# A change to a kernel

A Trainium2 kernel in raw Bass. Each change is traced through the code before it is run; then its result is given, and at the end why.

## The inputs

From the reference program:

~~~python
kernel_name = 'mk_decoder_postln_d1_seqx_r4_3a9f37'
~~~

The reference program's inputs, by name, type and shape:

~~~text
x: float32 [4, 512, 512]
ctx_2048: float32 [4, 512, 512]
L0_attn_Wq: float32 [512, 512]
L0_attn_Wkv_down: float32 [512, 128]
L0_attn_Wk_up: float32 [128, 512]
L0_attn_Wv_up: float32 [128, 512]
L0_xattn_W_qkv: float32 [1536, 512]
L0_xattn_W_o: float32 [512, 512]
L0_xattn_beta_q: float32 []
L0_xattn_beta_k: float32 []
L0_xattn_gate: float32 []
L0_xattn_log_tau: float32 []
L0_ffn_Wg: float32 [8, 512, 512]
L0_ffn_Wu: float32 [8, 512, 512]
L0_ffn_Wd: float32 [8, 512, 512]
L0_ffn_Ga: float32 [2, 512, 64]
L0_ffn_Gb: float32 [2, 64, 512]
L0_ffn_Ua: float32 [2, 512, 64]
L0_ffn_Ub: float32 [2, 64, 512]
L0_ffn_Da: float32 [2, 512, 64]
L0_ffn_Db: float32 [2, 64, 512]
L0_ffn_Wr: float32 [512, 8]
L0_ffn_temperature: float32 [1]
~~~

## The kernel

This version passes the check below. Parts that the changes do not touch are left out, as marked.

~~~python
import math
from contextlib import ExitStack
import numpy as np
import concourse.bass as bass
from concourse import mybir
from concourse.alu_op_type import AluOpType as ALU
ACT = mybir.ActivationFunctionType
AX = mybir.AxisListType.X
F32 = mybir.dt.float32
F16 = mybir.dt.float16
BF16 = mybir.dt.bfloat16
P = 128
B, S, D = 4, 512, 512
H, HD, NOPE = 16, 32, 8
ROPE = HD - NOPE
LAT = 128
E, F, R = 8, 512, 64
NL = 2
TOPK = 54
TT = S // P
DT = D // P
FT = F // P
N = B * S
NT = N // P
EPS = 1e-5
NEG = -1.0e30
SX = 16.0
SW = 64.0
SQ = 4.0
SV = 16.0
SP = 1024.0
SM = 16.0
SNM = 64.0
G = 4
TRI = sum((i + 1) * P for i in range(TT))
OFF = {4: 0, 3: 512, 1: 896, 2: 1024}
A_NEXT = ("xT", "c", "row", "rope", "rhi", "rlo", "v", "q0", "k0", "bqn", "maxn", "mTn")
A_KIND = {"mTn": "mT"}
A_PER = {"xT": DT, "c": 1, "row": 2 * TT, "v": TT, "q0": TT, "k0": TT, "q1": TT, "k1": TT, "mT": H // G, "pv": H}
A_BANK = {"xT": (6, 7, 6, 7),
# ... lines 41 to 50 left out
def steps(text):
    return [(k, int(i)) for k, i in (word.split(".") for word in text.split())]
A_PE = steps("""
    xT.0 xT.1 bk.0 bq.5 q1.0 k1.0 xT.2 xT.3 bk.1 q1.1 bq.6 k1.1 row.0 q1.2 bk.2 k1.2 c.0 pv.0 bq.7
    q1.3 row.1 bk.3 k1.3 row.2 mT.1 bq.8 pv.1 v.0 row.3 bk.4 bq.9 pv.2 row.4 bq.10 v.1 pv.3 bq.11 bk.5 v.2
    row.5 bq.12 row.6 bk.6 mT.2 pv.4 bq.13 row.7 bk.7 q0.0 bq.14 k0.0 pv.5 bk.8 q0.1 pv.6 k0.1 bk.9
    q0.2 bq.15 pv.7 k0.2 bk.10 pv.8 q0.3 k0.3 bk.11 mT.3 pv.9 bqn.0 bk.12 pv.10 bqn.1 bk.13 pv.11 bk.14
    pv.12 bqn.2 bk.15 pv.13 bqn.3 v.3 pv.14 mTn.0 bqn.4 pv.15
""")
A_ACT = steps("""
    xT.0 xT.1 exp.0 k1.0 xT.2 xT.3 exp.1 hi.0 k1.1 hi.1 row.0 k1.2 exp.2 c.0 pv.0 hi.2 row.1 k1.3 rhi.0 exp.3 row.2 rhi.1 pv.1
    row.3 v.0 exp.4 rhi.2 hi.4 pv.2 row.4 rhi.3 v.1 ln.0 pv.3 v.2 row.5 exp.5 rhi.4 hi.5 row.6 rhi.5 exp.6 pv.4
    hi.6 row.7 exp.7 rhi.6 k0.0 pv.5 exp.8 pv.6 k0.1 hi.8 rhi.7 exp.9 pv.7 k0.2 hi.9 exp.10 pv.8 hi.10 k0.3 exp.11 pv.9
    exp.12 pv.10 hi.12 exp.13 pv.11 hi.13 exp.14 pv.12 hi.14 exp.15 pv.13 v.3 pv.14 pv.15
""")
A_DVE = steps("""
    xT.0 xT.1 q1.0 max.5 xT.2 xT.3 q1.1 res.0 lo.0 q1.2 max.6 res.1 c.0 q1.3
    max.7 res.2 mT.1 rlo.0 max.8 rlo.1 v.0 max.9 rlo.2 res.3 max.10 v.1 lo.4 rlo.3 max.11 v.2
    ln.0 max.12 rlo.4 mT.2 max.13 lo.6 q0.0 rlo.5 max.14 q0.1 comb.0 q0.2 max.15
    lo.8 rlo.6 rlo.7 q0.3 mT.3 maxn.0 comb.1 lo.12 maxn.1 comb.2 maxn.2
    lo.14 maxn.3 v.3 mTn.0 maxn.4 comb.3
""")
A_POOL = steps("""
    rope.0 lo.1 rope.1 lo.2 rope.2 rope.3 rope.4 rope.5 lo.5 rope.6 rope.7 lo.9
    lo.10 lo.13
""")
A_START_PE = steps("""
    xT.0 xT.1 xT.2 xT.3 turn.0 turn.1 row.0 c.0 row.1 fold.0 row.2 v.0 row.3 turn.2 fold.1 row.4 v.1 turn.3 fold.2 v.2
    row.5 turn.4 fold.3 row.6 turn.5 fold.4 row.7 fold.5
""")
A_START_ACT = steps("""
    fold.0 fold.1 row.0 c.0 row.1 rhi.0 row.2 rhi.1 row.3 v.0 fold.2 rhi.2 row.4 rhi.3 v.1 fold.3 v.2 row.5 rhi.4 fold.4
    row.6 rhi.5 fold.5 row.7 rhi.6 rhi.7 k0.0 k0.1 k0.2 k0.3 v.3
""")
A_START_DVE = steps("""
    half.0 half.1 c.0 rlo.0 rlo.1 fold.0 v.0 rlo.2 half.2 fold.1 v.1 rlo.3 half.3 fold.2 v.2 rlo.4 half.4 fold.3 rlo.5
    half.5 fold.4 fold.5 q0.0 q0.1 q0.2 rlo.6 rlo.7 q0.3 maxn.0 maxn.1 maxn.2
    maxn.3 v.3 mTn.0 maxn.4
""")
LOW_DVE = (0, 4, 6, 8, 12, 14)
LOW_POOL = (1, 2, 5, 9, 10, 13)
HALVED = sorted(LOW_DVE + LOW_POOL)
def next_part(seq, kinds):
    return [u for u in seq if u[0] in kinds]
def own_part(seq, kinds):
    return [u for u in seq if u[0] not in kinds]
A_FIN = [("res", t) for t in range(TT)] + [("ln", 0)]
def _four(kind, *ts):
    return [(kind, t) for t in ts or range(4)]
B_BODY_PE = steps("""
    aT.0 aT.1 cT.0 cT.1 xT.0 cT.2 cT.3 out.0 xT.1 A.0 A.1 A.2 A.3 aT.2 out.1 aT.3 out.2 out.3 sc.0 xT.2 sc.1
    xT.3 CW.0 sc.2 CW.1 x2.0 x2.1 x2.2 CW.2 sc.3 CW.3 x2.3
""")
B_BODY_ACT = steps("""
    aT.0 cT.0 cT.1 cT.2 cT.3 A.0 top.2 aT.1 A.1 xT.0 top.3 A.2 aT.2 aT.3 xT.1 A.3 ln.0 sc.0 sc.1 xT.2 xT.3 x2.0
    x2.1 first.0 CW.0 sc.2 CW.1 first.1 x2.2 CW.2 CW.3 x2.3 sc.3
""")
B_THIRD_ACT = steps("""
# ... lines 109 to 111 left out
B_LAST_ACT = steps("""
    aT.0 ws.0 aT.1 xs.1 w.0 top.2 top.3 ws.1 aT.2 aT.3 w.1 ws.2 w.2 ln.0 ws.3 x2.0 x2.1 x2.2 x2.3 w.3
""")
B_BODY_DVE = steps("""
    aT.0 top.2 aT.1 norm.0 aT.2 norm.1 aT.3 xT.0 norm.2 norm.3 xT.1 ln.0 xT.2 xT.3 first.0 x2.0 x2.1 x2.2 x2.3
""")
B_BODY_POOL = steps("""
    cT.0 cT.1 cT.2 cT.3 A.0 A.1 A.2 A.3 CW.0 CW.1 CW.2 CW.3
""")
B_FIRST = [(k, t) for k in ("cT", "A", "wo") for t in range(4)]
B_FIRST += [("xT", 0), ("xT", 1), ("sc", 0), ("xT", 2), ("sc", 1), ("xT", 3), ("sc", 2), ("sc", 3), ("first", 0), ("first", 1)]
B_FIRST += [("CW", t) for t in range(4)]
B_LAST = steps("""
    aT.0 aT.1 out.0 out.1 top.2 top.3 norm.0 aT.2 aT.3 norm.1 out.2 out.3 norm.2 norm.3 ln.0 x2.0 x2.1 x2.2 x2.3
""")
B_BANK = {"aT": (3, 0, 2, 3),
# ... lines 128 to 135 left out
COPIED = {"cT": (0, 1, 0, 1), "A": (2, 3, 2, 3), "CW": (0, 1, 0, 1)}
B_NEXT = ("wo", "cT", "A", "CW", "xT", "sc")
def bank_before(bank, seq, n, earlier):
    at = lambda u: bank[u[0]][u[1]] if u[0] in bank else None
    for m in range(n - 1, -1, -1):
        if at(seq[m]) == at(seq[n]):
            return seq[m], False
    for u in reversed(earlier):
        if at(u) == at(seq[n]):
            return u, True
    return None, False
PAIRS = B // 2
UNITS = E * PAIRS
def rounds():
    yield "in", 0, 0
    yield "in", 0, 1
    for n in range(1, UNITS):
        yield "in", n, 0
        yield "out", n - 1, None
        yield "in", n, 1
    yield "out", UNITS - 1, None
C_ROUNDS = list(rounds())
C_AT = {u: r for r, u in enumerate(C_ROUNDS)}
STEPS = [(m, x) for m in (1, 5, 6, 2, 7, 3, 4) for x in range(2)]
STEP = {s: k for k, s in enumerate(STEPS)}
COPIES = [(name, x) for name in ("D", "s5", "s2", "C") for x in range(2)]
COPY = {c: k for k, c in enumerate(COPIES)}
BANK = {"A": 0, "D": 2, "E": 4, "C": 6}
PART = {1: "A", 5: "E", 6: "A", 2: "D", 7: "A", 3: "E", 4: "C"}
W_BLK = {1: 0, 2: 1, 4: 2, 5: 3, 6: 4, 7: 5, 3: 6}
X_BLK = {1: 0, 2: 1, 3: 3, 5: 4, 7: 5, 6: 6, 4: 7}
M_BLK = {1: 0, 2: 1, 4: 2, 5: 3, 6: 4, 7: 5, 3: 6}
D_BLK = {1: 0, 2: 1, 3: 2, 5: 3, 6: 4, 7: 5, 4: 6}
SLICES = [(e, m, f) for e in range(E) for m, f in ((0, 0), (1, 0), (0, 1), (1, 1), (2, 0), (2, 1))]
SLICE_AT = {u: q for q, u in enumerate(SLICES)}
EARLY = 4
MID_ORDER = ("m11", "m22", "S3", "S1", "S2", "m21", "S4")
MID_BLK = {"m11": 0, "m21": 1, "m22": 2, "S1": 3, "S2": 4, "S3": 5, "S4": 6}
GOLDEN_CENTER = 1.0 / math.e
GOLDEN_LOWER = 0.5 - math.log(4.0 / 3.0)
GOLDEN_UPPER = 0.5
class Chain:
    def __init__(self, eng, sem, base=0):
        self.eng, self.sem, self.base, self.n = eng, sem, base, 0
    def link(self, ins, wait=None):
        self.n += 1
        ins.then_inc(self.sem, 1)
        (wait or self.eng.wait_ge)(self.sem, self.base + self.n)
    def step(self, ins):
        self.n += 1
        ins.then_inc(self.sem, 1)
    def passed(self, wait=None):
        (wait or self.eng.wait_ge)(self.sem, self.base + self.n)
def decoder(nc, a):
    ctx = ExitStack()
    def sem(name):
        return ctx.enter_context(nc.semaphore(name))
    def sb(stack, name, shape, dt=F32):
        return stack.enter_context(nc.sbuf_tensor(name, shape, dt))
    with ctx:
        banks = ctx.enter_context(nc.psum_tensor("banks", [P, 8, 512], F32))
        max_ps = banks[:, 0:3, :].rearrange("p b n -> p (b n)")
        st_ps = banks[:, 3:6, :].rearrange("p b n -> p (b n)")
# ... lines 199 to 201 left out
        identb = sb(ctx, "identb", [P, P], BF16)
# ... lines 203 to 230 left out
        qcT = sb(sa, "qcT", [P, H, S], F16)
        kcT = sb(sa, "kcT", [P, H, S], F16)
# ... lines 233 to 239 left out
        nmf = sb(sa, "nmf", [P, TT, G])
        mask_qk = sb(sa, "mask_qk", [P, P], BF16)
# ... lines 242 to 296 left out
        w_fold = nc.dram_tensor("w_fold", (2, 3, D, F), F32, kind="Internal").ap()
# ... lines 298 to 300 left out
        own_rows = sem("own_rows")
# ... lines 302 to 311 left out
        roped = sem("roped")
# ... lines 313 to 315 left out
        max_done = sem("max_done")
# ... lines 317 to 388 left out
        y_stored = sem("y_stored")
        def a_bank(u):
            return banks[:, A_BANK[u[0]][u[1]], :]
        def a_count(b, u):
            return b * A_PER[A_KIND.get(u[0], u[0])] + (u[1] + 1)
        def a_upto(b, u):
            return b * A_PER[A_KIND.get(u[0], u[0])] + (u[1] + 1 + FREE)
        def place(i):
            return i % G * G + i // G
        def wait_low(eng, b, i):
            if i in LOW_DVE:
                eng.wait_ge(p_lo_dve, b * len(LOW_DVE) + (LOW_DVE.index(i) + 1 + FREE))
            elif i in LOW_POOL:
                eng.wait_ge(p_lo_pool, b * len(LOW_POOL) + (LOW_POOL.index(i) + 1 + FREE))
        def b_bank(u):
            return banks[:, B_BANK[u[0]][u[1]], :]
        def count(b, u):
            return b * 4 + (u[1] + 1)
        def upto(b, u):
            return b * 4 + (u[1] + 1 + FREE)
        def after(r, m, x):
            return r * len(STEPS) + STEP[m, x] + 1
        def copied(r, name, x):
            return r * len(COPIES) + COPY[name, x] + 1
        def c_bank(name, x):
            return BANK[name] + x
# ... lines 415 to 427 left out
        def wait_slice(eng, q):
            if q < EARLY:
                eng.wait_ge(w_early, 3 * (q + 1))
            else:
                eng.wait_ge(w_late, 3 * (q - EARLY + 1))
        def x_blocks(b, half, cols):
            first = 2 * (b % 2)
            return xc[:, b // 2, half, first:first + 2, :, cols].rearrange("p b k n -> p (b k) n")
        def wait_spare(eng, r, k):
            if r == 0:
                return
            kind, n, f = C_ROUNDS[r - 1]
            if kind == "in":
                v = 2 * n + f
                eng.wait_ge(mid_step, 8 * v + (2, 5, 3, 5)[k])
                if k == 1:
                    eng.wait_ge(mid_lo, 7 * v + 2)
            else:
                eng.wait_ge(out_step, 16 * n + (6, 8, 10, 12)[k])
        def wait_mid(eng, n, name):
            eng.wait_ge(mid_lo, 7 * (2 * n + 1) + MID_ORDER.index(name) + 1)
        def mid_value(name):
            if name in ("m11", "m21"):
                return {"m11": m11, "m21": m21}[name][:, :]
            return s5[1] if name == "m22" else msum[:, ("S1", "S2", "S3", "S4").index(name)]
        def slice_parts(q):
            e, m, f = SLICES[q]
            if m < 2:
                raw = stage[:, q % 2].rearrange("p (b k h n) -> p h b k n", b=2, k=2, h=2)
                sums = wsum[:, :, :].rearrange("p b (k n) -> p b k n", k=2)
                return [(w16[m][:, f, 1, 0:2], w16[m][:, f, 0, 0:2], raw[:, 0]),
                        (w16[m][:, f, 1, 2], w16[m][:, f, 0, 2], raw[:, 1, 1]),
                        (w16[m][:, f, 1, 3:7], w16[m][:, f, 0, 3:7], sums)]
            raw = stage[:, q % 2].rearrange("p (h n) -> p h n", h=2)
            return [(wd16[:, 1, 0:2, f], wd16[:, 0, 0:2, f], raw[:, :, 0:256]),
                    (wd16[:, 1, 2, f], wd16[:, 0, 2, f], raw[:, 1, 256:512]),
                    (wd16[:, 1, 3:7, f], wd16[:, 0, 3:7, f], wsum[:, :, :])]
        K3 = 3 * HD
        LORA = [("Ga", "Gb"), ("Ua", "Ub"), ("Da", "Db")]
        WN = ["Wg", "Wu", "Wd"]
        block = ctx.enter_context(nc.Block())
        @block.sync
        def _(sp):
            def load_x(dst, b, done):
                sp.dma_start(dst[:, :, :], a["x"][b].rearrange("(t p) d -> p t d", p=P)).then_inc(done, 16)
# ... lines 473 to 490 left out
            sp.dma_start(temp[:, 0:1], a["temperature"].partition_broadcast(P)).then_inc(s_loaded, 16)
            def move_values(b, half):
                dst, src = (v[:, :, :, :].rearrange("p (j g) t n -> p j g (t n)", j=G)[:, :, 2 * half:2 * half + 2] for v in (vcat, vnext))
                sp.wait_ge(a_ready["pv"], a_upto(b - 1, ("pv", half * 8 + 7)))
                sp.dma_start(dst, src).then_inc(v_moved[half], 16)
            sp.wait_ge(a_ready["xT"], a_upto(0, ("xT", DT - 1)))
            load_x(x_in, 1, x_loaded)
            def store_fold(n):
                sp.wait_ge(lora_added, 4 * (n + 1))
                sp.dma_start(w_fold[n // 3, n % 3].rearrange("(t p) n -> p t n", p=P), w_raw[n])\
                    .then_inc(fold_stored if n else cat_stored, 16)
            store_fold(0)
            sp.wait_ge(cat_stored, 16)
            sp.wait_ge(a_drained["v"], a_upto(0, ("v", TT - 1)))
            move_values(0, 0)
            move_values(0, 1)
            for n in (5, 4, 1, 2, 3):
                store_fold(n)
            sp.wait_ge(fold_stored, 5 * 16)
            sp.wait_ge(res_read, FREE)
            load_x(x_res, 0, res_loaded)
            with sp.Fori(1, B - 1) as b:
                sp.wait_ge(a_ready["xT"], a_upto(b, ("xT", DT - 1)))
                load_x(x_in, b + 1, x_loaded)
                sp.wait_ge(a_drained["v"], a_upto(b, ("v", TT - 1)))
                move_values(b, 0)
                move_values(b, 1)
# ... lines 518 to 522 left out
            def load_x1(b):
                sp.dma_start(x1row[:, :, :], resid[:, bass.ds(b * TT, TT), :]).then_inc(x1_fetched, 16)
            def load_context(b):
                sp.dma_start(c_raw[:, :, :], a["ctx"][b].rearrange("(t p) d -> p t d", p=P)).then_inc(ctx_loaded, 16)
            for k in ("q1", "k1"):
                sp.wait_ge(a_ready[k], a_upto(B - 1, (k, TT - 1)))
            for half in range(2):
                sp.wait_ge(v_moved[half], B * 16 + FREE)
            sp.dma_start(raw_q[:, :, :], a["W_qkv"][0:D].rearrange("(t p) n -> p t n", p=P)).then_inc(bq_loaded, 16)
            load_context(0)
# ... lines 533 to 544 left out
            def load_slice(q):
                e, m, f = SLICES[q]
                src = w_fold[e, m] if e < NL else a[WN[m]][e]
                if m < 2:
                    src = src.rearrange("(t p) (h i n) -> i p t h n", p=P, h=2, i=2)[f]
                    dst = stage[:, q % 2].rearrange("p (t h n) -> p t h n", t=4, h=2)
                else:
                    src = src.rearrange("(h i p) n -> i p h n", h=2, i=2)[f]
                    dst = stage[:, q % 2].rearrange("p (h n) -> p h n", h=2)
                for h in range(2):
                    to, of = (dst[:, :, h], src[:, :, h]) if m < 2 else (dst[:, h], src[:, h])
                    sp.dma_start(to, of).then_inc(slice_loaded[q % 2], 16)
# ... lines 557 to 571 left out
        def _(pool):
            for s in [max_done, st_ready, exp_done, p_lo_pool, p_lo_dve, roped, cat_lo, nm_ready, v_moved[0], v_moved[1], comb_done, res_read,
                      att_ready, x2_kept] + \
                    [d[k] for d in (a_ready, a_drained) for k in A_PER] + [d[k] for d in (b_ready, b_drained) for k in B_BANK] + \
                    [b_low[k] for k in COPIED]:
                pool.sem_inc(s, FREE)
            for t in (identf, ident16, identb):
                pool.memset(t[:, :], 0.0).then_inc(consts, 1)
            pool.memset(mask_qk[:, :], 0.0).then_inc(consts, 1)
            pool.memset(mask_kq[:, :], 0.0).then_inc(consts, 1)
            pool.memset(eps[:, :], EPS).then_inc(consts, 1)
# ... lines 583 to 585 left out
            pool.memset(vnext_whole[:, :, :, HD:HD + 1], 1.0).then_inc(consts, 1)
            pool.wait_ge(consts, 10)
            for t in (identf, ident16, identb):
                pool.affine_select(out=t[:, :], in_=t[:, :], compare_op=ALU.not_equal, fill=1.0, base=0,
                                   pattern=[[-1, P]], channel_multiplier=1).then_inc(consts, 1)
            pool.affine_select(out=mask_qk[:, :], in_=mask_qk[:, :], compare_op=ALU.is_ge, fill=NEG, base=0,
                               pattern=[[-1, P]], channel_multiplier=1).then_inc(consts, 1)
            pool.affine_select(out=mask_kq[:, :], in_=mask_kq[:, :], compare_op=ALU.is_ge, fill=NEG, base=0,
                               pattern=[[1, P]], channel_multiplier=-1).then_inc(consts, 1)
            own_row = kcT[K3:K3 + G, :, :].rearrange("p (g j) n -> p g j n", j=G)
            pool.wait_ge(consts, 15)
            pool.memset(kcT[K3:K3 + G, :, :], 0.0).then_inc(own_rows, 1)
            pool.wait_ge(own_rows, 1)
            pool.affine_select(out=own_row, in_=own_row, compare_op=ALU.not_equal, fill=SNM, base=0,
                               pattern=[[0, H // G], [-1, G], [0, S]], channel_multiplier=1).then_inc(own_rows, 1)
            pool.wait_ge(own_rows, 2)
            pool.wait_ge(cossin_loaded, 16)
            def heads(seq, b, nxt):
                for k, i in seq:
                    if k == "rope":
                        n, t = nxt * (2 * TT) + i, i // 2
                        pool.wait_ge(a_drained["row"], a_upto(nxt, ("row", i)))
                        pool.wait_ge(roped, n * 4 + FREE)
                        pair = rows[:, i % 4, :, NOPE:HD].rearrange("p h (i two) -> p h i two", two=2)
                        for j, dst in ((0, turn_a), (1, turn_b)):
                            cs = cossin[:, j, t].unsqueeze(1).to_broadcast([P, H, ROPE // 2, 2])
                            nc.gpsimd.tensor_tensor(dst[:, :, :, :], pair, cs, ALU.mult).then_inc(roped, 1)
                        pool.wait_ge(roped, n * 4 + (2 + FREE))
                        half = NOPE + ROPE // 2
                        nc.gpsimd.tensor_tensor(rows[:, i % 4, :, NOPE:half], turn_a[:, :, :, 0], turn_a[:, :, :, 1],
                                                ALU.subtract).then_inc(roped, 1)
                        nc.gpsimd.tensor_tensor(rows[:, i % 4, :, half:HD], turn_b[:, :, :, 1], turn_b[:, :, :, 0],
                                                ALU.add).then_inc(roped, 1)
                    elif k == "lo":
                        pool.wait_ge(p_hi, b * len(HALVED) + (HALVED.index(i) + 1))
                        nc.gpsimd.tensor_tensor(plo[:, i % 2, :], pf[:, i % 2, :], phi[:, i % 2, :], ALU.subtract).then_inc(p_lo_pool, 1)
            heads(next_part(A_POOL, A_NEXT), None, 0)
            with pool.Fori(0, B - 1) as b:
                heads(A_POOL, b, b + 1)
            heads(own_part(A_POOL, A_NEXT), B - 1, None)
            def cross(seq, nxt):
                for k, t in seq:
                    dst = {"cT": cxT, "A": kq, "CW": cw}[k]
                    pool.wait_ge(b_hi[k], count(nxt, (k, t)))
                    nc.gpsimd.tensor_tensor(dst[:, 1, t, :], copyf[:, COPIED[k][t], :], dst[:, 0, t, :], ALU.subtract)\
                        .then_inc(b_low[k], 1)
            def step(signal, ins):
                ins.then_inc(signal, 1)
# ... lines 634 to 653 left out
            def slice_blocks(q):
                m = SLICES[q][1]
                if m < 2:
                    raw = stage[:, q % 2].rearrange("p (t h n) -> p t h n", t=4, h=2)
                    a11, a12, a21, a22 = raw[:, 0:2, 0], raw[:, 2:4, 0], raw[:, 0:2, 1], raw[:, 2:4, 1]
                    sums = [wsum[:, j].rearrange("p (k n) -> p k n", k=2) for j in range(4)]
                else:
                    raw = stage[:, q % 2].rearrange("p (h n) -> p h n", h=2)
                    a11, a12, a21, a22 = raw[:, 0, 0:256], raw[:, 0, 256:512], raw[:, 1, 0:256], raw[:, 1, 256:512]
                    sums = [wsum[:, j] for j in range(4)]
                return a11, a12, a21, a22, sums
# ... lines 665 to 686 left out
            def early_lows(q):
                for k, (lo, hi, raw) in enumerate(slice_parts(q)):
                    pool.wait_ge(w_hi2, 3 * q + k + 1)
                    nc.gpsimd.tensor_tensor(lo, raw, hi, ALU.subtract).then_inc(w_early, 1)
# ... lines 691 to 694 left out
            def mid_low(v, names):
                for name in names:
                    i = v * 7 + MID_ORDER.index(name)
                    blk = MID_BLK[name]
                    pool.wait_ge(mid_hi, i + 1)
                    nc.gpsimd.tensor_tensor(mid16[:, v % 3, 1, blk], mid_value(name), mid16[:, v % 3, 0, blk], ALU.subtract)\
                        .then_inc(mid_lo, 1)
# ... lines 702 to 714 left out
        def _(pe):
            def three(out, l, r, n, done=None):
                for i in range(n):
                    for j, (x, y) in enumerate(((0, 0), (0, 1), (1, 0))):
                        mm = nc.tensor.matmul(out, l(x, i), r(y, i), start=(i == 0 and j == 0),
                                              stop=(i == n - 1 and j == 2))
                if done is not None:
                    mm.then_inc(done, 1)
                return mm
            pe.wait_ge(consts, 15)
            def heads(seq, b, nxt, earlier, first=0, end=None):
                for n, (k, i) in enumerate(seq[:end]):
# ... lines 727 to 758 left out
                    elif k == "v":
                        if i == 0:
                            pe.wait_ge(a_drained["c"], a_upto(own, ("c", 0)))
                        three(bank, lambda x, j: cT[:, x, i * P:(i + 1) * P], lambda y, j: wvu[:, y, :], 1, done)
                    elif k in ("q0", "k0", "q1", "k1"):
                        row = 2 * i + (k[0] == "k")
                        pe.wait_ge(cat_lo, own * (2 * TT) + (row + 1 + FREE))
                        out = bank.bitcast(F16)
                        for j in range(8):
                            src = cat[:, row, (k[1] == "1") * 8 + j].rearrange("p a n -> p (a n)")
                            mm = nc.tensor.transpose(out[0:K3, j * P:(j + 1) * P], src, ident16[:, :])
                        mm.then_inc(done, 1)
                    elif k in ("bq", "bqn"):
                        pe.wait_ge(max_done, (own * H + i) * 4 + FREE)
                        if k == "bqn" and i == 0:
                            for name in ("q0", "k0"):
                                pe.wait_ge(a_drained[name], a_upto(own, (name, TT - 1)))
                        if k == "bq" and i == 8:
                            for name in ("q1", "k1"):
                                pe.wait_ge(a_drained[name], a_upto(own, (name, TT - 1)))
                        for t in range(TT):
                            w = (t + 1) * P
                            o = OFF[t + 1]
                            nc.tensor.matmul(max_ps[:, o:o + w], qcT[0:K3, i, t * P:(t + 1) * P], kcT[0:K3, i, 0:w],
                                             start=True, stop=False)
                            mm = nc.tensor.matmul(max_ps[:, o + w - P:o + w], identb[:, :], mask_qk[:, :],
                                                  start=False, stop=True)
                        mm.then_inc(max_ready, 1)
                    elif k in ("mT", "mTn"):
                        pe.wait_ge(nm_ready, own * (H // G) + (i + 1 + FREE))
                        out = bank.bitcast(F16)
                        for t in range(TT):
                            mm = nc.tensor.transpose(out[:, t * P:(t + 1) * P], nm16[:, t, :], ident16[:, :])
                        mm.then_inc(done, 1)
                    elif k == "bk":
                        if i == 0:
                            pe.wait_ge(own_rows, 2)
                        if i % G == 0:
                            pe.wait_ge(a_drained["mT"], a_upto(own, ("mT", i // G)))
                        pe.wait_ge(exp_done, own * H + (i + FREE))
                        for t in range(TT):
                            w = S - t * P
                            o = OFF[TT - t]
                            nc.tensor.matmul(st_ps[:, o:o + w], kcT[0:K3 + G, i, t * P:(t + 1) * P],
                                             qcT[0:K3 + G, i, t * P:S], start=True, stop=False)
                            mm = nc.tensor.matmul(st_ps[:, o:o + P], identb[:, :], mask_kq[:, :], start=False, stop=True)
                        mm.then_inc(st_ready, 1)
                    elif k == "pv":
                        wait_low(pe, own, i)
                        if i not in HALVED:
                            pe.wait_ge(exp_done, own * H + (i + 1 + FREE))
                        if i % 8 == 0:
                            pe.wait_ge(v_moved[i // 8], own * 16 + (16 + FREE))
                        for q in range(TT):
                            out = bank[:, q * (HD + 1):(q + 1) * (HD + 1)]
                            for t in range(q + 1):
# ... lines 815 to 818 left out
                                high, low = vcat_halved[:, place(i), t, 0:HD + 1], vcat_halved[:, place(i), t, HD + 2:2 * HD + 2]
                                nc.tensor.matmul(out, phi[:, i % 2, o:o + P], high, start=t == 0, stop=False)
                                nc.tensor.matmul(out[:, 0:HD], phi[:, i % 2, o:o + P], low, start=False, stop=False)
                                mm = nc.tensor.matmul(out, plo[:, i % 2, o:o + P], high, start=False, stop=t == q)
                        mm.then_inc(done, 1)
            def turn_factor(n):
                pe.wait_ge(factors_loaded[n], 32)
                if n >= 2:
                    pe.wait_ge(lora_lo, 2 * (n - 1))
                for t in range(4):
                    mm = nc.tensor.transpose(banks[0:R, 4 + n % 2, t * P:(t + 1) * P], la_raw[:, n, t, :], identf[:, :])
                mm.then_inc(la_turned, 1)
            def low_rank(n):
                pe.wait_ge(lora_lo, 2 * (n + 1))
                for t in range(4):
                    ts = slice(t * P, (t + 1) * P)
                    if n:
                        pe.wait_ge(lora_added, 4 * (n - 1) + t + 1)
                    three(banks[:, t, :], lambda x, i: laT[:, n % 2, x, ts], lambda y, i: lb16[:, n % 2, y, :], 1, lora_mm)
            for u in A_START_PE:
                if u[0] == "turn":
                    turn_factor(u[1])
                elif u[0] == "fold":
                    low_rank(u[1])
                else:
                    at = next_part(A_PE, A_NEXT).index(u)
                    heads(next_part(A_PE, A_NEXT), None, 0, [], at, at + 1)
            at = next_part(A_PE, A_NEXT).index(("q0", 0))
            pe.wait_ge(lora_added, 24)
            heads(next_part(A_PE, A_NEXT), None, 0, [], at)
            for k in ("xT", "c", "row", "v", "q0", "k0"):
                pe.wait_ge(a_drained[k], a_upto(0, (k, A_PER[k] - 1)))
            pe.wait_ge(a_drained["mT"], a_upto(0, ("mT", 0)))
            with pe.Fori(0, B - 1) as b:
                heads(A_PE, b, b + 1, A_PE)
            heads(own_part(A_PE, A_NEXT), B - 1, B, A_PE)
            pe.wait_ge(max_done, B * H * 4 + FREE)
            pe.wait_ge(exp_done, B * H + FREE)
            for k in ("q1", "k1", "mT", "pv"):
                pe.wait_ge(a_drained[k], a_upto(B - 1, (k, A_PER[k] - 1)))
            def cross(seq, b, nxt, earlier):
                for n, (k, t) in enumerate(seq):
                    u = (k, t)
                    own = nxt if k in B_NEXT else b
                    if k in B_BANK:
                        v, before = bank_before(B_BANK, seq, n, earlier)
                        if v is not None:
                            of = nxt if v[0] in B_NEXT else b
                            pe.wait_ge(b_drained[v[0]], upto(of - 1 if before else of, v))
                        bank = b_bank(u)
                    if k == "cT":
                        if t == 0:
                            pe.wait_ge(ctx_loaded, own * 16 + 16)
                        for i in range(4):
                            mm = nc.tensor.transpose(bank[:, i * P:(i + 1) * P], c_raw[:, i, t * P:(t + 1) * P], identf[:, :])
                        mm.then_inc(b_ready[k], 1)
                    elif k == "wo":
# ... lines 876 to 933 left out
            def product(out, l, r, k, start, stop):
                for i in range(k):
                    for j, (x, y) in enumerate(((0, 0), (0, 1), (1, 0))):
                        mm = nc.tensor.matmul(out, l(x, i), r(y, i), start=start and i == 0 and j == 0,
                                              stop=stop and i == k - 1 and j == 2, skip_group_check=True)
                return mm
# ... lines 940 to 972 left out
        def _(act):
            def scaled(out, in_, scale):
                return nc.scalar.activation(out, in_, ACT.Copy, scale=scale)
            act.wait_ge(consts, 15)
            def heads(seq, b, nxt):
                for k, i in seq:
                    u = (k, i)
# ... lines 980 to 1001 left out
                    elif k in ("k0", "k1"):
                        act.wait_ge(a_ready[k], a_upto(own, u))
                        half = int(k[1])
                        if i == 0:
                            act.wait_ge(st_ready, (own - 1) * H + (8 * half + 8 + FREE))
                        scaled(kcT[0:K3, half * 8:half * 8 + 8, i * P:(i + 1) * P],
                               a_bank(u).bitcast(F16)[0:K3, :].rearrange("p (h n) -> p h n", h=8), 1.0).then_inc(a_drained[k], 1)
                    elif k == "rhi":
                        act.wait_ge(roped, own * (8 * TT) + (4 * (i + 1) + FREE))
                        act.wait_ge(a_ready["qk"[i % 2] + "1"], a_upto(own - 1, ("qk"[i % 2] + "1", i // 2)))
                        dst = cat[:, i, :, 0:2] if i % 2 == 0 else cat[:, i, :, 0:3:2]
# ... lines 1013 to 1042 left out
            def factor_halves(n):
                act.wait_ge(factors_loaded[n], 32)
                if n >= 2:
                    act.wait_ge(lora_mm, 4 * (n - 1))
                scaled(lb16[:, n % 2, 0, :], lb_raw[:, n], SW).then_inc(lora_hi, 1)
                act.wait_ge(la_turned, n + 1)
                scaled(laT[:, n % 2, 0, :], banks[0:R, 4 + n % 2, :], SW).then_inc(lora_hi, 1)
# ... lines 1050 to 1069 left out
            def slice_scaled(q):
                act.wait_ge(slice_loaded[q % 2], 32 * (q // 2 + 1))
                scaled(stage[:, q % 2], stage[:, q % 2], SW).then_inc(w_scaled, 1)
            def slice_high(q):
                scale = SW
                if q < EARLY:
                    act.wait_ge(w_scaled, q + 1)
                    scale = 1.0
                else:
                    act.wait_ge(slice_loaded[q % 2], 32 * (q // 2 + 1))
                for k, (lo, hi, raw) in enumerate(slice_parts(q)):
                    if k == 2:
                        act.wait_ge(ws_step, 4 * (q + 1))
                    scaled(hi, raw, scale).then_inc(w_hi2, 1)
            def differences_high(p, k):
                act.wait_ge(xs_step, (2 * p + k + 1) * 8)
                scaled(xc[:, p, 0, 4:8, k], xsum[:, :, :], 1.0).then_inc(xs_hi, 1)
# ... lines 1087 to 1156 left out
            def route():
                act.wait_ge(r_step, 2)
                nc.scalar.activation(rt[:, 3], rt[:, 2], ACT.Sigmoid).then_inc(r_act, 1)
                act.wait_ge(r_act, 2)
                nc.scalar.activation(rt[:, 4], rt[:, 3], ACT.Abs, bias=negc[:, 0:1]).then_inc(r_act, 1)
                act.wait_ge(r_act, 3)
                nc.scalar.activation(rt[:, 5], rt[:, 4], ACT.Exp, scale=-1.0 / 0.1).then_inc(r_act, 1)
                nc.scalar.activation(rt[:, 6], rt[:, 4], ACT.Exp, scale=-1.0 / 0.3).then_inc(r_act, 1)
            def final_norm(p):
                act.wait_ge(f_var, (p + 1) * 2 * TT)
                nc.scalar.activation(lnv[:, :], mv[:, :, 1], ACT.Ln, bias=eps[:, 0:1]).then_inc(f_ln, 1)
                act.wait_ge(f_ln, p + 1)
                nc.scalar.activation(rstd[:, :], lnv[:, :], ACT.Exp, scale=-0.5).then_inc(f_rstd, 1)
            def copy(r, name, x):
                m, part = {"D": (1, "A"), "s5": (5, "E"), "s2": (6, "A"), "C": (7, "A")}[name]
                act.wait_ge(c_mm, after(r, m, x))
                if name in ("D", "C"):
                    wait_free(act, r, name, x)
                    dst = banks[:, c_bank(name, x), :]
                else:
                    wait_spare(act, r, x + 2 * (name == "s2"))
                    dst = (s5 if name == "s5" else s2)[x]
                scaled(dst, banks[:, c_bank(part, x), :], 1.0).then_inc(c_copied, 1)
            def silu(out, in_):
                return nc.scalar.activation(out, in_, ACT.Silu, scale=1.0 / (SX * SW))
            def mid_high(v, name):
                act.wait_ge(mid_step, 8 * v + {"m11": 1, "m22": 2, "S3": 4, "S1": 5, "S2": 6, "m21": 7, "S4": 8}[name])
                scaled(mid16[:, v % 3, 0, MID_BLK[name]], mid_value(name), 1.0).then_inc(mid_hi, 1)
# ... lines 1185 to 1232 left out
        def _(dve):
            ts_, tt_, stt = nc.vector.tensor_scalar, nc.vector.tensor_tensor, nc.vector.scalar_tensor_tensor
            def low(out, src, hi, scale):
                return stt(out=out, in0=src, scalar=scale, in1=hi, op0=ALU.mult, op1=ALU.subtract)
            dve.wait_ge(consts, 15)
            def wait_apart(signal, value):
                dve.wait_ge(signal, value)
                dve.sem_inc(passed, 1)
            def refine(chain, n0, n1):
                y, t, v = rstd[:, n0:n1], nwt[:, n0:n1], mv[:, n0:n1, 1]
                chain.link(tt_(t, y, y, ALU.mult))
                chain.link(stt(out=t, in0=v, scalar=EPS, in1=t, op0=ALU.add, op1=ALU.mult))
                chain.link(ts_(t, t, -0.5, 1.5, ALU.mult, ALU.add))
                chain.link(tt_(y, y, t, ALU.mult))
            def heads(seq, b, nxt):
                for k, i in seq:
                    u = (k, i)
                    own = nxt if k in A_NEXT else b
                    if k in ("xT", "c", "v"):
# ... lines 1252 to 1260 left out
                        ins.then_inc(a_drained[k], 1)
                    elif k == "rlo":
                        dve.wait_ge(cat_hi, own * (2 * TT) + (i + 1))
                        dst = cat[:, i, :, 2] if i % 2 == 0 else cat[:, i, :, 1]
                        tt_(dst, rows[:, i % 4], cat[:, i, :, 0], ALU.subtract).then_inc(cat_lo, 1)
                    elif k in ("q0", "q1"):
                        half = int(k[1])
                        dve.wait_ge(a_ready[k], a_upto(own, u))
                        if i == 0:
                            dve.wait_ge(st_ready, (own - 1) * H + (8 * half + 8 + FREE))
                        nc.vector.tensor_copy(qcT[0:K3, half * 8:half * 8 + 8, i * P:(i + 1) * P],
                                              a_bank(u).bitcast(F16)[0:K3, :].rearrange("p (h n) -> p h n", h=8))\
                            .then_inc(a_drained[k], 1)
                    elif k in ("max", "maxn"):
                        g = own * H + i
                        if i % G == 0:
                            dve.wait_ge(nm_ready, own * (H // G) + (i // G + FREE))
                        dve.wait_ge(max_ready, g + 1)
                        for t in (3, 2, 0, 1):
                            o, w = OFF[t + 1], (t + 1) * P
                            nc.vector.tensor_reduce(nmf[:, t, i % G:i % G + 1], max_ps[:, o:o + w], AX, ALU.max, negate=True)\
                                .then_inc(max_done, 1)
                        if i % G == G - 1:
                            dve.wait_ge(max_done, g * 4 + (4 + FREE))
                            dve.wait_ge(a_ready["mT"], own * (H // G) + (i // G + FREE))
                            ts_(nm16[:, :, K3:K3 + G], nmf[:, :, :], 1.0 / SNM, None, ALU.mult).then_inc(nm_ready, 1)
                    elif k in ("mT", "mTn"):
                        dve.wait_ge(a_ready["mT"], a_upto(own, u))
                        dve.wait_ge(st_ready, (own - 1) * H + (i * G + G + FREE))
                        src = a_bank(u).bitcast(F16)[K3:K3 + G, 0:S]
                        nc.vector.tensor_copy(qcT[K3:K3 + G, i * G:(i + 1) * G, :], src.unsqueeze(1).to_broadcast([G, G, S]))\
                            .then_inc(a_drained["mT"], 1)
                    elif k == "lo":
                        dve.wait_ge(p_hi, own * len(HALVED) + (HALVED.index(i) + 1))
                        tt_(plo[:, i % 2, :], pf[:, i % 2, :], phi[:, i % 2, :], ALU.subtract).then_inc(p_lo_dve, 1)
                    elif k == "comb":
# ... lines 1297 to 1300 left out
                        o4 = att[:, :, i * P:(i + 1) * P].rearrange("p t (h n) -> p h t n", h=G)
                        chain.link(nc.vector.reciprocal(rsum[:, :, :], src[:, :, :, HD]))
                        tt_(o4, src[:, :, :, 0:HD], rsum[:, :, :].unsqueeze(3).to_broadcast([P, G, TT, HD]), ALU.mult).then_inc(comb_done, 1)
                    elif k == "res":
# ... lines 1305 to 1311 left out
                        wait_apart(res_read, was * TT + (i + 1 + FREE))
                        chain.link(nc.vector.bn_stats(stats[:, i, :], row), wait_apart)
                        nc.vector.bn_aggr(mv[:, i, :], stats[:, i, :]).then_inc(var_ready, 1)
                    elif k == "ln":
                        was = b - 1
# ... lines 1317 to 1331 left out
            def factor_lows(n):
                dve.wait_ge(lora_hi, 2 * n + 1)
                low(lb16[:, n % 2, 1, :], lb_raw[:, n], lb16[:, n % 2, 0, :], SW).then_inc(lora_lo, 1)
                dve.wait_ge(lora_hi, 2 * n + 2)
                low(laT[:, n % 2, 1, :], banks[0:R, 4 + n % 2, :], laT[:, n % 2, 0, :], SW).then_inc(lora_lo, 1)
            def add_product(n):
                dve.wait_ge(wf_loaded[n], 16)
                for t in range(4):
                    dve.wait_ge(lora_mm, 4 * n + t + 1)
                    stt(out=w_raw[n][:, t], in0=banks[:, t, :], scalar=1.0 / (SW * SW), in1=w_raw[n][:, t],
                        op0=ALU.mult, op1=ALU.add).then_inc(lora_added, 1)
# ... lines 1343 to 1402 left out
            def cross(seq, b, nxt):
                chain = None if b is None else Chain(dve, b_step, b * B_STEPS)
                for k, t in seq:
# ... lines 1406 to 1417 left out
                    elif k == "norm":
# ... lines 1419 to 1428 left out
                        wait_apart(b_drained["out"], upto(b, ("out", t)))
                        chain.link(nc.vector.bn_stats(stats[:, t, :], row), wait_apart)
                        nc.vector.bn_aggr(mv[:, t, :], stats[:, t, :]).then_inc(b_var, 1)
                    elif k == "ln":
                        dve.wait_ge(b_rstd, b + 1)
# ... lines 1434 to 1453 left out
            def over(x):
                return x.unsqueeze(2).to_broadcast(wide)
            rsum_, mx, none, some, fsum = (rs1[:, n] for n in range(5))
            def weigh():
                dve.wait_ge(r_act, 5)
                chain.link(ts_(zone, inh, float(np.float32(GOLDEN_LOWER)), None, ALU.is_ge))
                chain.link(stt(out=zone, in0=inh, scalar=GOLDEN_UPPER, in1=zone, op0=ALU.is_le, op1=ALU.mult))
                chain.link(tt_(w, e1, zone, ALU.mult))
                chain.link(nc.vector.tensor_reduce(rsum_, w, AX, ALU.add))
                chain.link(ts_(none, rsum_, 1e-8, None, ALU.is_lt))
                chain.link(ts_(some, none, -1.0, 1.0, ALU.mult, ALU.add))
                chain.link(nc.vector.tensor_copy(cur, fb))
                first_of()
                chain.link(nc.vector.tensor_copy(msk, eq))
                chain.link(stt(out=cur, in0=eq, scalar=-2.0, in1=cur, op0=ALU.mult, op1=ALU.add))
            def first_of():
                chain.link(nc.vector.tensor_reduce(mx, cur, AX, ALU.max))
                chain.link(tt_(eq, cur, over(mx), ALU.is_equal))
                chain.link(nc.vector.tensor_copy(pr, eq))
                src, dst = pr, pr2
                for sh in (1, 2, 4):
                    chain.link(tt_(dst[:, :, sh:E], src[:, :, sh:E], src[:, :, 0:E - sh], ALU.add))
                    chain.link(nc.vector.tensor_copy(dst[:, :, 0:sh], src[:, :, 0:sh]))
                    src, dst = dst, src
                chain.link(stt(out=eq, in0=src, scalar=1.0, in1=eq, op0=ALU.is_equal, op1=ALU.mult))
# ... lines 1479 to 1496 left out
            def moments(c):
                for t in range(TT):
                    at = c % 2 * TT + t
                    dve.wait_ge(out_step, 16 * (UNITS - 2 + c // 2 + 1))
                    final.link(nc.vector.bn_stats(stats[:, at, :], resid[:, c * TT + t, :]))
                    nc.vector.bn_aggr(mv[:, at, :], stats[:, at, :]).then_inc(f_var, 1)
            def final_norm(p):
                dve.wait_ge(f_rstd, p + 1)
                refine(final, 0, 2 * TT)
                for t in range(2 * TT):
                    row = resid[:, p * 2 * TT + t, :]
                    ts_(row, row, mv[:, t, 0:1], rstd[:, t:t + 1], ALU.subtract, ALU.mult).then_inc(y_ready, 1)
            def slice_low(q):
                for k, (lo, hi, raw) in enumerate(slice_parts(q)):
                    dve.wait_ge(w_hi2, 3 * q + k + 1)
                    low(lo, raw, hi, SW).then_inc(w_late, 1)
            def add_saved(r, x, saved, name):
                if name == "A":
                    dve.wait_ge(c_copied, copied(r, "C", x))
                else:
                    dve.wait_ge(c_mm, after(r, 3, x))
                k = c_bank(name, x)
                tt_(saved, banks[:, k, :], saved, ALU.add).then_inc(c_sum, 1)
            def hidden(r, v):
                up = SM / (SX * SW)
                first = 8 * v
                def mid_free(name):
                    if v:
                        dve.wait_ge(mid_lo, 7 * (v - 1) + MID_ORDER.index(name) + 1)
                def sums_done(k):
                    dve.wait_ge(c_sum, 4 * r + k)
                def stepped(k):
                    dve.wait_ge(mid_step, first + k)
# ... lines 1530 to 1561 left out
                def weighed(i, j, x, value):
                    for t in range(2):
                        row = (2 * p + i) * TT + 2 * x + t
                        part = resid[:, row, j * 256:(j + 1) * 256]
                        ins = stt(out=part, in0=value[:, t * 256:(t + 1) * 256], scalar=wt[:, row, e:e + 1], in1=part,
                                  op0=ALU.mult, op1=ALU.add)
                        ins.then_inc(out_step, 1)
                def weighed_bank(i, j, m, name):
                    for x in range(2):
                        dve.wait_ge(c_mm, after(r, m, x))
                        weighed(i, j, x, banks[:, c_bank(name, x), :])
                def weighed_saved(i, j, saved, name, sums):
                    for x in range(2):
                        add_saved(r, x, saved[x], name)
                    for x in range(2):
                        dve.wait_ge(c_sum, 4 * r + sums + x)
                        weighed(i, j, x, saved[x])
# ... lines 1579 to 1602 left out
FREE = 16
A_NORM = TT + 4
TOP_STEPS = 1 + 2 * ((TOPK - 1) // 8)
B_STEPS = 3 * TT + 4
COEF_STEPS = 7
R_STEPS = 45
def rotary_tables():
    freqs = np.float32(1.0) / np.float32(10000.0) ** (np.arange(0, ROPE, 2, dtype=np.float32) / np.float32(ROPE))
    emb = np.arange(S, dtype=np.float32)[:, None] * freqs[None, :].astype(np.float32)
    c, s = np.cos(emb), np.sin(emb)
    both = np.stack([np.stack([c, s], -1), np.stack([s, c], -1)])
    return np.ascontiguousarray(both.reshape(2, TT, P, ROPE // 2, 2).transpose(2, 0, 1, 3, 4)).astype(np.float32)
def kernel(**inputs):
# ... lines 1616 to 1630 left out
    for short, v in arrays.items():
        aps[short] = nc.dram_tensor("in_" + short, v.shape, mybir.dt.from_np(v.dtype), kind="ExternalInput").ap()
    y = nc.dram_tensor("y", (N, D), F32, kind="ExternalOutput")
# ... lines 1634 to 1638 left out
~~~

## The check

Each version is built for the chip and then run in the instruction-level simulator with its race detector on. The run must end, and the outputs must be finite and agree with the reference within bounds. A version can fail by a data race, a semaphore race, a deadlock, NaN or inf, wrong values, a read of memory that it has not written, or a refusal by the build. The simulator fills memory that was never written with NaN and refuses most reads of bytes that still belong to an earlier tile.

## Change 1, to the kernel above

~~~diff
--- before.py
+++ after.py
@@ -76,16 +76,16 @@
 """)
 A_START_PE = steps("""
     xT.0 xT.1 xT.2 xT.3 turn.0 turn.1 row.0 c.0 row.1 fold.0 row.2 v.0 row.3 turn.2 fold.1 row.4 v.1 turn.3 fold.2 v.2
-    row.5 turn.4 fold.3 row.6 turn.5 fold.4 row.7 fold.5
+    row.5 v.3 turn.4 fold.3 row.6 turn.5 fold.4 row.7 fold.5
 """)
 A_START_ACT = steps("""
-    fold.0 fold.1 row.0 c.0 row.1 rhi.0 row.2 rhi.1 row.3 v.0 fold.2 rhi.2 row.4 rhi.3 v.1 fold.3 v.2 row.5 rhi.4 fold.4
-    row.6 rhi.5 fold.5 row.7 rhi.6 rhi.7 k0.0 k0.1 k0.2 k0.3 v.3
+    fold.0 fold.1 row.0 c.0 row.1 rhi.0 row.2 rhi.1 row.3 v.0 fold.2 rhi.2 row.4 rhi.3 v.1 fold.3 v.2 row.5 v.3 rhi.4 fold.4
+    row.6 rhi.5 fold.5 row.7 rhi.6 rhi.7 k0.0 k0.1 k0.2 k0.3
 """)
 A_START_DVE = steps("""
-    half.0 half.1 c.0 rlo.0 rlo.1 fold.0 v.0 rlo.2 half.2 fold.1 v.1 rlo.3 half.3 fold.2 v.2 rlo.4 half.4 fold.3 rlo.5
+    half.0 half.1 c.0 rlo.0 rlo.1 fold.0 v.0 rlo.2 half.2 fold.1 v.1 rlo.3 half.3 fold.2 v.2 v.3 rlo.4 half.4 fold.3 rlo.5
     half.5 fold.4 fold.5 q0.0 q0.1 q0.2 rlo.6 rlo.7 q0.3 maxn.0 maxn.1 maxn.2
-    maxn.3 v.3 mTn.0 maxn.4
+    maxn.3 mTn.0 maxn.4
 """)
 LOW_DVE = (0, 4, 6, 8, 12, 14)
 LOW_POOL = (1, 2, 5, 9, 10, 13)
@@ -94,6 +94,8 @@
     return [u for u in seq if u[0] in kinds]
 def own_part(seq, kinds):
     return [u for u in seq if u[0] not in kinds]
+A_FIRST_PE = [u for u in A_START_PE if u[0] not in ("turn", "fold")]
+A_FIRST_PE += [u for u in next_part(A_PE, A_NEXT) if u not in A_FIRST_PE]
 A_FIN = [("res", t) for t in range(TT)] + [("ln", 0)]
 def _four(kind, *ts):
     return [(kind, t) for t in ts or range(4)]
@@ -395,6 +397,8 @@
             return b * A_PER[A_KIND.get(u[0], u[0])] + (u[1] + 1 + FREE)
         def place(i):
             return i % G * G + i // G
+        def max_bank(b, i):
+            return st_ps if b is None and i in (1, 3) else max_ps
         def wait_low(eng, b, i):
             if i in LOW_DVE:
                 eng.wait_ge(p_lo_dve, b * len(LOW_DVE) + (LOW_DVE.index(i) + 1 + FREE))
@@ -501,11 +505,11 @@
                     .then_inc(fold_stored if n else cat_stored, 16)
             store_fold(0)
             sp.wait_ge(cat_stored, 16)
+            for n in range(1, 6):
+                store_fold(n)
             sp.wait_ge(a_drained["v"], a_upto(0, ("v", TT - 1)))
             move_values(0, 0)
             move_values(0, 1)
-            for n in (5, 4, 1, 2, 3):
-                store_fold(n)
             sp.wait_ge(fold_stored, 5 * 16)
             sp.wait_ge(res_read, FREE)
             load_x(x_res, 0, res_loaded)
@@ -592,13 +596,7 @@
                                pattern=[[-1, P]], channel_multiplier=1).then_inc(consts, 1)
             pool.affine_select(out=mask_kq[:, :], in_=mask_kq[:, :], compare_op=ALU.is_ge, fill=NEG, base=0,
                                pattern=[[1, P]], channel_multiplier=-1).then_inc(consts, 1)
-            own_row = kcT[K3:K3 + G, :, :].rearrange("p (g j) n -> p g j n", j=G)
             pool.wait_ge(consts, 15)
-            pool.memset(kcT[K3:K3 + G, :, :], 0.0).then_inc(own_rows, 1)
-            pool.wait_ge(own_rows, 1)
-            pool.affine_select(out=own_row, in_=own_row, compare_op=ALU.not_equal, fill=SNM, base=0,
-                               pattern=[[0, H // G], [-1, G], [0, S]], channel_multiplier=1).then_inc(own_rows, 1)
-            pool.wait_ge(own_rows, 2)
             pool.wait_ge(cossin_loaded, 16)
             def heads(seq, b, nxt):
                 for k, i in seq:
@@ -620,6 +618,13 @@
                         pool.wait_ge(p_hi, b * len(HALVED) + (HALVED.index(i) + 1))
                         nc.gpsimd.tensor_tensor(plo[:, i % 2, :], pf[:, i % 2, :], phi[:, i % 2, :], ALU.subtract).then_inc(p_lo_pool, 1)
             heads(next_part(A_POOL, A_NEXT), None, 0)
+            pool.wait_ge(roped, 2 * TT * 4 + FREE)
+            own_row = kcT[K3:K3 + G, :, :].rearrange("p (g j) n -> p g j n", j=G)
+            pool.memset(kcT[K3:K3 + G, :, :], 0.0).then_inc(own_rows, 1)
+            pool.wait_ge(own_rows, 1)
+            pool.affine_select(out=own_row, in_=own_row, compare_op=ALU.not_equal, fill=SNM, base=0,
+                               pattern=[[0, H // G], [-1, G], [0, S]], channel_multiplier=1).then_inc(own_rows, 1)
+            pool.wait_ge(own_rows, 2)
             with pool.Fori(0, B - 1) as b:
                 heads(A_POOL, b, b + 1)
             heads(own_part(A_POOL, A_NEXT), B - 1, None)
@@ -769,7 +774,9 @@
                             mm = nc.tensor.transpose(out[0:K3, j * P:(j + 1) * P], src, ident16[:, :])
                         mm.then_inc(done, 1)
                     elif k in ("bq", "bqn"):
-                        pe.wait_ge(max_done, (own * H + i) * 4 + FREE)
+                        free = i - 1 if b is None and 0 < i < G else i
+                        pe.wait_ge(max_done, (own * H + free) * 4 + FREE)
+                        score = max_bank(b, i)
                         if k == "bqn" and i == 0:
                             for name in ("q0", "k0"):
                                 pe.wait_ge(a_drained[name], a_upto(own, (name, TT - 1)))
@@ -779,9 +786,9 @@
                         for t in range(TT):
                             w = (t + 1) * P
                             o = OFF[t + 1]
-                            nc.tensor.matmul(max_ps[:, o:o + w], qcT[0:K3, i, t * P:(t + 1) * P], kcT[0:K3, i, 0:w],
+                            nc.tensor.matmul(score[:, o:o + w], qcT[0:K3, i, t * P:(t + 1) * P], kcT[0:K3, i, 0:w],
                                              start=True, stop=False)
-                            mm = nc.tensor.matmul(max_ps[:, o + w - P:o + w], identb[:, :], mask_qk[:, :],
+                            mm = nc.tensor.matmul(score[:, o + w - P:o + w], identb[:, :], mask_qk[:, :],
                                                   start=False, stop=True)
                         mm.then_inc(max_ready, 1)
                     elif k in ("mT", "mTn"):
@@ -841,11 +848,11 @@
                 elif u[0] == "fold":
                     low_rank(u[1])
                 else:
-                    at = next_part(A_PE, A_NEXT).index(u)
-                    heads(next_part(A_PE, A_NEXT), None, 0, [], at, at + 1)
-            at = next_part(A_PE, A_NEXT).index(("q0", 0))
+                    at = A_FIRST_PE.index(u)
+                    heads(A_FIRST_PE, None, 0, [], at, at + 1)
+            at = A_FIRST_PE.index(("q0", 0))
             pe.wait_ge(lora_added, 24)
-            heads(next_part(A_PE, A_NEXT), None, 0, [], at)
+            heads(A_FIRST_PE, None, 0, [], at)
             for k in ("xT", "c", "row", "v", "q0", "k0"):
                 pe.wait_ge(a_drained[k], a_upto(0, (k, A_PER[k] - 1)))
             pe.wait_ge(a_drained["mT"], a_upto(0, ("mT", 0)))
@@ -1278,7 +1285,7 @@
                         dve.wait_ge(max_ready, g + 1)
                         for t in (3, 2, 0, 1):
                             o, w = OFF[t + 1], (t + 1) * P
-                            nc.vector.tensor_reduce(nmf[:, t, i % G:i % G + 1], max_ps[:, o:o + w], AX, ALU.max, negate=True)\
+                            nc.vector.tensor_reduce(nmf[:, t, i % G:i % G + 1], max_bank(b, i)[:, o:o + w], AX, ALU.max, negate=True)\
                                 .then_inc(max_done, 1)
                         if i % G == G - 1:
                             dve.wait_ge(max_done, g * 4 + (4 + FREE))
~~~

### Trace

1. The diff, in order.
 - Start lists: `v.3` moves to just after `row.5` (PE, ACT) and just after `v.2` (DVE). Touches the `v` banks, `vnext`, `a_ready/a_drained["v"]`.
 - `A_FIRST_PE`: the true PE prologue order, `turn`/`fold` removed, then the remaining next-units.
 - `max_bank(b, i)`: `st_ps` (banks 3 to 5) when `b is None and i in (1, 3)`, else `max_ps` (banks 0 to 2).
 - SP: `store_fold(1..5)` now precedes the `v` wait and `move_values`.
 - Pool: `own_row` memset and select on `kcT[96:100]` move behind the first ropes, with a new wait on `roped`.
 - PE `bq`/`bqn`: the `max_done` threshold uses `free`, and the output is `score`.
 - PE prologue indexes `A_FIRST_PE`.
 - DVE `max`/`maxn` read `max_bank(b, i)`.

2. Does `A_FIRST_PE` equal the issue order? From `A_START_PE` without turn/fold it is xT.0 to xT.3, row.0, c.0, row.1, row.2, v.0, row.3, row.4, v.1, v.2, row.5, v.3, row.6, row.7. The appended rest of `next_part(A_PE, A_NEXT)` is q0.0, k0.0 through k0.3, bqn.0 to bqn.3, mTn.0, bqn.4. The tail call starts at the index of q0.0, so nothing is doubled or skipped. The `+=` comprehension is evaluated before the list is extended, and its names are already defined above it. The PE bank wait in `heads` is partly left out. If it follows `bank_before`, it gets the sequence really issued.

3. Does the early `v.3` close a cycle? Just before it, PE has fold.2, v.2, row.5. PE fold.2 needs `lora_lo` 6 (DVE half.2) and `lora_added` up to 8 (DVE fold.1), and both lie before DVE v.2. PE v.3 needs cT, drained since v.0. ACT reaches v.3 after fold.3, v.2, row.5. ACT fold.3 needs `la_turned` 4 (turn.3, before PE fold.2) and `lora_mm` 8 (PE fold.1). DVE stands at v.3 having finished half.3, fold.2 and v.2. Whichever of row.5 or v.2 last held the bank, its drain on ACT or DVE comes before v.3 on that engine. Every dependency points backwards.

4. After v.3: PE turn.4 waits `lora_lo >= 6`, already produced. PE fold.3 waits `lora_lo >= 8` (half.3) and `lora_added` up to 12 (fold.2), both before DVE v.3. ACT rhi.4 follows v.3, then DVE rlo.4 follows ACT. ACT fold.4 needs turn.5's predecessor turn.4, which PE issues after v.3. DVE half.4 follows ACT fold.4. The chain advances to fold.5 without a back edge.

5. Is the prologue's `v.3` data still safe for its readers? The four v units stay in ascending order on PE, ACT and DVE, so counts of the form `i + 1` keep their meaning. SP still waits `a_drained["v"]` at 0 + 4 + 16 = 20 before `move_values(0, ...)`. PE waits the same total before its `Fori`. The ones column of `vnext` is set among the constants. Closed by `sp.wait_ge(a_drained["v"], a_upto(0, ("v", TT - 1)))`.

6. SP order. `store_fold(n)` waits `lora_added >= 4 * (n + 1)`: 8, 12, 16, 20, 24. DVE produces them in order, through fold.5, before its first q0, and no fold step needs `v_moved`. So SP cannot hang there. `w_raw[n]` is complete when stored, since all four of its adds are counted. The later `fold_stored >= 80` remains, so no count is lost. If an unseen consumer took a partial `fold_stored` count, the new order could matter. No printed line does so. The Trainium skill's DMA page says that when two DMAs in flight share one semaphore, a wait for a partial count can pass before one of them has fully landed, and 80 is the full total here.

7. Pool move. The ropes increment `roped` four times each: 8 × 4 = 32, plus FREE 16 gives 48, and `2 * TT * 4 + FREE` = 48. The wait is met once the ropes finish. Rope.0 of the first trip has n = 8 and waits 48 as well. Do early readers see unset rows? Prologue `bqn` reads `kcT[0:K3]`, partitions 0 to 95 only. The first reader of 96 to 99 is `bk.0`, with `pe.wait_ge(own_rows, 2)`. ACT `k0` writes partitions 0 to 95 only, and DVE `mTn` writes `qcT`, not `kcT`, so the later memset overlaps no other writer printed. The memset and select are themselves separated by `pool.wait_ge(own_rows, 1)`, which the skill's GPSIMD page makes necessary.

8. The alternating score banks, first trips, `own = 0`.
 - bqn.0: free 0, waits 16, writes banks 0 to 2.
 - bqn.1: free 0, waits 16, writes banks 3 to 5 while maxn.0 reads 0 to 2.
 - bqn.2: free 1, waits 20, so the four reductions of maxn.0 are done before banks 0 to 2 are rewritten.
 - bqn.3: free 2, waits 24, so maxn.1 has finished with banks 3 to 5.
 - bqn.4: not below G, waits 32, after maxn.3.
 DVE waits `max_ready` 1, 2, 3, 4, 5, one per PE unit. The VectorE queue is strict FIFO by the skill's PSUM page, so each count of four names one head.

9. Do banks 3 to 5 still hold prologue data when bqn.1 writes? Bank 3 served `low_rank`, and `pe.wait_ge(lora_added, 24)` follows its last DVE read. Banks 4 and 5 served `turn_factor`. `low_rank(5)` waited `lora_lo >= 12`, produced by DVE's reads after ACT's `lora_hi`. Both readers are done. Widths 512, 384, 128 and 256 at offsets 0, 512, 896 and 1024 fit three banks, and none crosses a boundary. Each accumulation group closes before the next opens in bank 1 or 4.

10. Does `bk.0` in trip 0 overwrite scores still being read? Its `exp_done >= 16` is free at once. But PE has passed bqn.4's wait of 32 on `max_done`, which includes maxn.3's reads of `st_ps`. A second guard is the `a_drained["mT"]` wait before the loop. Trip 0's bq.5 waits 5 × 4 + 16 = 36, after maxn.4. No collision remains.

11. Do PE and DVE choose the same bank? PE passes None in the prologue. DVE's prologue call is left out, and its `cross` has `None if b is None`, the same convention. In loops `b` is the loop value, so both take `max_ps`. In the tail, b = 3 and only `max.5` onward occur. Agreement holds on the printed lines.

12. Forecast. No printed line yields a fault. The riskiest new access is bqn.1 and bqn.3 writing `st_ps`. It is closed before by `lora_added >= 24` and `lora_lo >= 12`, between the two by the threshold 24 on `max_done`, and after by bqn.4's threshold 32. What is left uncertain is the omitted parts of `heads` and unseen users of `fold_stored`. The change should pass.

Verdict before the run: it passes the check (chance of passing: 86 in 100).

### Result

The version passed the check. It also gave the right result on a Trainium2 chip.

## Why change 1 passed

A near version failed with a data race:

~~~text
RaceCondition: Serialization hazard (Pool instruction with Q7 core 6 writing SBUF partitions 96-111 then Pool instruction with Q7 core 0 writing SBUF partitions 96-111): the earlier instruction is Pool instruction #52 and engine Pool is only synchronized with Pool instructions through #50 when the current instruction issues; two Q7 cores both reading, or both writing, the same 16 SBUF partitions at the same time can corrupt data and hang the Pool engine (seen on trn2 hardware). Make the Pool engine wait for the earlier instruction's completion before it issues the current one.
Earlier instruction:
[cut]
~~~

From that version to this one:

~~~diff
--- before.py
+++ after.py
@@ -619,4 +619,5 @@
                         nc.gpsimd.tensor_tensor(plo[:, i % 2, :], pf[:, i % 2, :], phi[:, i % 2, :], ALU.subtract).then_inc(p_lo_pool, 1)
             heads(next_part(A_POOL, A_NEXT), None, 0)
+            pool.wait_ge(roped, 2 * TT * 4 + FREE)
             own_row = kcT[K3:K3 + G, :, :].rearrange("p (g j) n -> p g j n", j=G)
             pool.memset(kcT[K3:K3 + G, :, :], 0.0).then_inc(own_rows, 1)
@@ -624,4 +625,5 @@
             pool.affine_select(out=own_row, in_=own_row, compare_op=ALU.not_equal, fill=SNM, base=0,
                                pattern=[[0, H // G], [-1, G], [0, S]], channel_multiplier=1).then_inc(own_rows, 1)
+            pool.wait_ge(own_rows, 2)
             with pool.Fori(0, B - 1) as b:
                 heads(A_POOL, b, b + 1)
~~~

The likeliest place to break was the moved Pool block. Pool's `heads(next_part(A_POOL, A_NEXT), None, 0)` ends with rope.7, whose subtract and add write `rows` on all partitions, so core 6 writes 96-111. `memset(kcT[K3:K3 + G])` starts at partition 96, and cores count from the operand's start, so core 0 writes that group.

Rope.7 itself waits only for `roped` 7*4+2+16 = 46, its multiplies. `pool.wait_ge(roped, 2 * TT * 4 + FREE)` waits for 48, the subtract and add included.

The near version lacks this wait. Its message has core 6 then core 0 on 96-111, earlier instruction #52, Pool synchronized through #50. Likely #52 is the add and the later one the memset, which fits 46 against 48.

The second added line, `pool.wait_ge(own_rows, 2)`, orders the core-0 select before the loop's ropes on core 6. Removing that line alone: not run.

In the earlier kernel the block stood before the ropes, with its own `pool.wait_ge(own_rows, 2)` after it. The GPSIMD page agrees that consecutive Pool instructions are no barrier between cores.

The trace in hindsight. The forecast was right. Step 7 decided it by counting 48, but did not state the cross-core hazard that this wait closes, and passed over Pool's own `own_rows` wait of 2 before the loop.

Step 7 is false on "which the skill's GPSIMD page makes necessary": memset and select both start at partition 96 and cover 4 partitions, so both are core 0's, while the page's rule concerns partitions that a different core wrote.

The other counts recount correctly: `max_done` 16, 16, 20, 24, 32; `lora_added` 8 to 24; `fold_stored` 80.

Steps 3, 9 and 11 lean on left-out lines: drains and other users of banks 3 to 5, and DVE's prologue call. The pass settles the doubts over omitted `heads` lines and `fold_stored` users for the simulated run.

To carry over. When a Pool instruction on a partition slice not starting at 0 moves next to full-partition Pool work, map both to Q7 cores from each operand's start, and check for a completion wait on each side that counts the last neighbouring instruction.
